# A change to a kernel

A Trainium2 kernel in raw Bass. Each change is traced through the code before it is run; then its result is given, and at the end why.

## The inputs

From the reference program:

~~~python
kernel_name = 'mk_vit_tower_postln_d4_tok_img768_r4_96759a'
~~~

The reference program's inputs, by name, type and shape:

~~~text
x: float32 [64, 64, 64, 3]
L0_tok_W: float32 [768, 192]
L0_tok_b: float32 [192]
L0_tok_pos_emb: float32 [16, 192]
L0_attn_w_attn: float32 [192, 576]
L0_attn_b_attn: float32 [576]
L0_attn_w_proj: float32 [192, 192]
L0_attn_b_proj: float32 [192]
L0_attn_rel_emb: float32 [511, 16]
L0_ffn_W1: float32 [768, 192]
L0_ffn_b1: float32 [768]
L0_ffn_W2: float32 [192, 768]
L0_ffn_b2: float32 [192]
L0_ffn_s_gelu: float32 []
L0_ffn_s_out: float32 []
L1_attn_qkv_weight: float32 [576, 192]
L1_attn_proj_weight: float32 [192, 192]
L1_ffn_qkv_w: float32 [192, 2304]
L1_ffn_qkv_b: float32 [2304]
L1_ffn_q_norm_w: float32 [64]
L1_ffn_q_norm_b: float32 [64]
L1_ffn_k_norm_w: float32 [64]
L1_ffn_k_norm_b: float32 [64]
L1_ffn_wg_w: float32 [192, 10]
L1_ffn_wg0_w: float32 [192, 2]
L1_ffn_wg1_w: float32 [192, 2]
L1_ffn_proj_w: float32 [768, 192]
L1_ffn_proj_b: float32 [192]
L2_attn_qkv_w: float32 [576, 192]
L2_attn_qkv_b: float32 [576]
L2_attn_grassman_scale: float32 []
L2_attn_conv_w: float32 [12, 24]
L2_attn_conv_b: float32 [12]
L2_attn_proj_w: float32 [192, 192]
L2_attn_proj_b: float32 [192]
L2_ffn_Wg: float32 [192, 8]
L2_ffn_bg: float32 [8]
L2_ffn_W1: float32 [8, 192, 768]
L2_ffn_b1: float32 [8, 768]
L2_ffn_W2: float32 [8, 768, 192]
L2_ffn_b2: float32 [8, 192]
L3_attn_sp_w: float32 [16, 192]
L3_attn_sp_b: float32 [16]
L3_attn_in_w: float32 [576, 192]
L3_attn_in_b: float32 [576]
L3_attn_out_w: float32 [192, 192]
L3_attn_out_b: float32 [192]
L3_attn_qw: float32 []
L3_ffn_router_w: float32 [192, 8]
L3_ffn_w_gate: float32 [8, 192, 192]
L3_ffn_w_up: float32 [8, 192, 192]
L3_ffn_w_down: float32 [8, 192, 192]
L3_ffn_ws_gate: float32 [192, 768]
L3_ffn_ws_up: float32 [192, 768]
L3_ffn_ws_down: float32 [768, 192]
L3_ffn_sg_w: float32 [192, 1]
L3_ffn_sg_b: float32 [1]
~~~

## The kernel

This version passes the check below. Parts that the changes do not touch are left out, as marked.

~~~python
import concourse.bass as bass
from concourse import mybir
from concourse.alu_op_type import AluOpType as ALU
from contextlib import ExitStack
import math
import numpy as np
FP32 = mybir.dt.float32
FP32R = mybir.dt.float32r
BF16 = mybir.dt.bfloat16
U32 = mybir.dt.uint32
ACT = mybir.ActivationFunctionType
AX = mybir.AxisListType
D = 192
SEQ = 16
IMAGES = 64
TOKENS = IMAGES * SEQ
P = 128
TILES = TOKENS // P
PAIRS = TILES // 2
H = 12
HD = D // H
WD = 64
KC = D // 2
KR = D - P
KB = KC + 1
GROUP = 32
NG = P // GROUP
# ... lines 28 to 33 left out
class Steps:
    def __init__(self, eng, sem, per=0, index=None, before=0):
        self.eng, self.sem, self.per, self.index, self.n, self.before = eng, sem, per, index, 0, before
    def link(self, ins):
        self.n += 1
        ins.then_inc(self.sem, 1)
        self.eng.wait_ge(self.sem, (0 if self.index is None else self.index * self.per) + self.n + self.before)
    def end(self):
        assert self.index is None or self.n == self.per, (self.n, self.per)
# ... lines 43 to 52 left out
    for _ in range(3):
# ... lines 54 to 56 left out
def at_least(eng, s, value):
    if not (isinstance(value, int) and value <= 0):
        eng.wait_ge(s, value)
# ... lines 60 to 71 left out
def vit_tower(nc, I, out, stop=99):
    ctx = ExitStack()
    with ctx:
        def sb(name, shape, dt=FP32):
            return ctx.enter_context(nc.sbuf_tensor(name, shape, dt))
        scratch = ExitStack()
        def local(name, shape, dt=FP32):
            return scratch.enter_context(nc.sbuf_tensor(name, shape, dt))
        of_phase = []
        def sem(name):
            of_phase.append(nc.alloc_semaphore(name))
            return of_phase[-1]
        def lasting(name):
            return ctx.enter_context(nc.semaphore(name))
# ... lines 86 to 90 left out
        PS = ctx.enter_context(nc.psum_tensor("PS", [P, 8, BANK], FP32))
        X = sb("X", [P, TILES, D])
# ... lines 93 to 104 left out
        S, PT = sb("S", [P, H, GROUP]), sb("PT", [P, H, GROUP])
        smax, rsum, rinv = sb("smax", [P, H]), sb("rsum", [P, H]), sb("rinv", [P, H])
        Y = sb("Y", [P, D])
        YT = sb("YT", [KB, 2, P])
# ... lines 109 to 155 left out
        ident, iota10, block01, half01, l2_scale, l3_qw, rel, moe_b1 = pack("lasting", ctx, (
            ("ident", (P,)), ("iota10", (10,)), ("block01", (GROUP,)), ("half01", (2,)), ("l2_scale", (3,)),
            ("l3_qw", (1,)), ("rel", (HD,)), ("moe_b1", (E, FC))))
        l2_qkv, l2_proj, mix_a, mix_b, moe_g = pack("l2", ctx, (
# ... lines 160 to 173 left out
        def landed(eng, *names):
            for n in names:
                s = loaded[n]
                eng.wait_ge(s, 32 if any(s is packs[m][2] for m in in_two) else 16)
        def keep_warm(pe, n, bank=7):
            for _ in range(n):
                pe.matmul(PS[:, bank, 0:(H + 2) * GROUP], identb[:], mask_block[:], start=True, stop=True, skip_group_check=True)
# ... lines 181 to 199 left out
            def _(sp):
                load(sp, "tok_w")
                load_patches(sp, 1)
                load_patches(sp, 3)
                load(sp, "l0")
                bias_rows(sp, in_two)
            @block.scalar
            def _(act):
                load_patches(act, 0)
                load(act, "front")
                load_patches(act, 2)
                load(act, "lasting")
# ... lines 212 to 272 left out
                def _(sp):
                    if split:
                        for j in range(2):
                            load_set(sp, j, j, split)
# ... lines 277 to 305 left out
                def _(act):
                    if transpose:
                        for m in range(PAIRS):
                            act.wait_ge(turned, m + 1)
                            act.activation(XT[0:KC, :, m * 2 * P:(m + 1) * 2 * P],
                                           PS[0:KC, m, :].rearrange("p (c n) -> p c n", c=2), ACT.Copy).then_inc(copied, 1)
                        act.wait_ge(copied, PAIRS)
# ... lines 313 to 333 left out
        def attention(name, wqkv, wproj, w_names, mask, causal_rel=False, head_norm=False, quantum=False, loads=()):
# ... lines 335 to 341 left out
            QKV, VB, SB, QVB, YB, TB, OB = range(7)
            nq = 2 if quantum else 1
            if head_norm:
# ... lines 345 to 348 left out
                with nc.Block() as block:
# ... lines 350 to 360 left out
                    def _(act):
                        for t in range(TILES):
                            act.wait_ge(s["cent"], t + 1)
                            act.activation(SQA[:, t], CNA[:, t], ACT.Square).then_inc(s["sqd"], 1)
                            if t < 2:
                                landed(act, "w_qkv")
                                act.activation(w_qkvh[:, t, VALUES:], w_qkv[:, t, VALUES:], ACT.Copy).then_inc(s["wh"], 1)
                    @block.gpsimd
                    def _(pool):
                        for c in range(2):
                            pool.wait_ge(s["wh"], c + 1)
                            pool.tensor_tensor(w_qkvl[:, c, VALUES:], w_qkv[:, c, VALUES:], w_qkvh[:, c, VALUES:],
                                               ALU.subtract).then_inc(s["wl"], 1)
                            pool.wait_ge(s["wl"], c + 1)
                    @block.vector
                    def _(dve):
                        st = Steps(dve, s["batch"])
                        for t in range(TILES):
                            qk = PS[:, t, 0:2 * D].rearrange("p (h d) -> p h d", d=HD)
# ... lines 380 to 383 left out
                        for half in range(2):
                            ts = slice(half * TILES // 2, (half + 1) * TILES // 2)
# ... lines 386 to 390 left out
                        for half in range(2):
                            ts = slice(half * TILES // 2, (half + 1) * TILES // 2)
# ... lines 393 to 399 left out
                    def _(pe):
                        landed(pe, *w_names)
                        for t in range(TILES):
                            for c in range(2):
                                last = pe.matmul(PS[:, QKV, t * HD:(t + 1) * HD], XT[:, c, t * P:(t + 1) * P],
                                                 wqkv[:, c, 2 * D:wv], start=(c == 0), stop=(c == 1), skip_group_check=True)
                        last.then_inc(s["sp"], 1)
                        keep_warm(pe, 24)
                    @block.scalar
                    def _(act):
                        landed(act, "l3_qw")
                        act.activation(mixw[:, 0:1], l3_qw[:], ACT.Exp, scale=-1.0).then_inc(s["qw"], 1)
# ... lines 412 to 433 left out
            with nc.Block() as block:
                @block.sync
                def _(sp):
                    for n in loads:
                        load(sp, n)
                @block.gpsimd
                def _(pool):
                    if head_norm:
                        for i in range(TILES):
                            cols = slice(i * SLICE, (i + 1) * SLICE)
                            pool.wait_ge(s["wh"], 3 + i)
                            pool.tensor_tensor(w_qkvl[:, :, cols], w_qkv[:, :, cols], w_qkvh[:, :, cols],
                                               ALU.subtract).then_inc(s["wl"], 1)
                        pool.wait_ge(s["wl"], 2 + TILES)
                @block.tensor
                def _(pe):
# ... lines 450 to 462 left out
                    def turn_output(i):
                        at_least(pe, s["yn"], i + 1)
                        for c in range(2):
                            last = pe.transpose(PS[0:KC, TB, c * P:(c + 1) * P], Y[:, c * KC:(c + 1) * KC], ident[:])
                        last.then_inc(s["yt"], 1)
                    def project_output(i):
                        at_least(pe, s["ytc"], i + 1)
                        at_least(pe, s["added"], i)
                        for c in range(2):
                            last = pe.matmul(PS[:, OB, 0:D], YT[:, c, :], wproj[:, c, :], start=(c == 0), stop=(c == 1))
                        last.then_inc(s["proj"], 1)
                    def score(i):
                        at_least(pe, s["qkt"], i + 1)
                        at_least(pe, s["expin"], i)
                        pe.matmul(PS[:, SB, 0:nh * GROUP], identb[:], mask[:, 0:nh * GROUP], start=True, stop=False,
                                  skip_group_check=True)
                        for h in range(nh):
                            for g in range(NG):
                                r = slice(g * GROUP, g * GROUP + HD)
                                last = pe.matmul(PS[g * GROUP:(g + 1) * GROUP, SB, h * GROUP:(h + 1) * GROUP],
                                                 QKT[r, h, :], QKT[r, nh + h, :], start=False, stop=True,
                                                 skip_group_check=True)
                        last.then_inc(s["score"], 1)
                    def turn(i, first, ahead):
# ... lines 487 to 501 left out
                        if quantum:
                            at_least(pe, s["qft"], i + 1)
                            at_least(pe, s["qadd"], i)
                            for g in range(NG):
                                r = slice(g * GROUP, (g + 1) * GROUP)
                                last = pe.matmul(PS[r, QVB, 0:D], QFT[r, :], X[r, i, :], start=True, stop=True,
                                                 skip_group_check=True)
# ... lines 509 to 527 left out
                def _(act):
# ... lines 529 to 551 left out
                    def output_out(i):
                        act.wait_ge(s["yt"], i + 1)
                        at_least(act, s["proj"], i)
                        act.activation(YT[0:KC, :, :], PS[0:KC, TB, 0:2 * P].rearrange("p (c n) -> p c n", c=2),
                                       ACT.Copy).then_inc(s["ytc"], 1)
                    def exponents(i):
# ... lines 558 to 615 left out
                            dve.scalar_tensor_tensor(xi, o, mixw[:, 1:2], xi, ALU.mult, ALU.add).then_inc(s["added"], 1)
                        else:
                            dve.tensor_tensor(xi, o, xi, ALU.add).then_inc(s["added"], 1)
# ... lines 619 to 634 left out
                        dve.tensor_tensor(S[:], sc_ps, spread(smax[:], GROUP), ALU.subtract).then_inc(s["expin"], 1)
# ... lines 636 to 680 left out
        def wide_attention():
# ... lines 682 to 692 left out
            with nc.Block() as block:
                @block.tensor
                def _(pe):
                    landed(pe, "w_proj", "w_projb")
                    def product(bank, i, block):
                        ts = slice(i * P, (i + 1) * P)
# ... lines 699 to 717 left out
                    def turn_output(i):
                        pe.wait_ge(k["yn"], i + 1)
                        for j in range(6):
                            last = pe.transpose(PS[:, 4 + j // 3, (j % 3) * P:(j % 3 + 1) * P], YW[:, j * P:(j + 1) * P], ident[:])
                        last.then_inc(k["yt"], 1)
                    def project_output(i):
                        pe.wait_ge(k["ytc"], i + 1)
                        for j in range(6):
                            pe.matmul(PS[:, 7, 0:D], YTW[:, j, :], w_proj[:, j, :], start=(j == 0), stop=False)
                        pe.matmul(PS[:, 7, 0:D], ones[:], w_projb[:], start=False, stop=True).then_inc(k["proj"], 1)
# ... lines 728 to 730 left out
                    for i in range(TILES):
                        pe.wait_ge(k["affine"], i * 4 + 4)
                        pe.wait_ge(k["vcopy"], i + 1)
                        pe.matmul(PS[:, 6, 0:H * GROUP], identb[:], mask_block[:, 0:H * GROUP], start=True, stop=False,
                                  skip_group_check=True)
                        for h in range(H):
                            for g in range(NG):
                                r = slice(g * GROUP, (g + 1) * GROUP)
                                for d in range(2):
                                    last = pe.matmul(PS[r, 6, h * GROUP:(h + 1) * GROUP], KW[r, i % 2, 2 * h + d, :],
                                                     KW[r, i % 2, 2 * H + 2 * h + d, :], start=False, stop=True,
                                                     skip_group_check=True)
# ... lines 743 to 746 left out
                        pe.wait_ge(k["pt"], i + 1)
# ... lines 748 to 752 left out
                        last.then_inc(k["pv"], 1)
# ... lines 754 to 756 left out
                    pe.wait_ge(k["added"], TILES - 1)
                    project_output(TILES - 1)
                @block.scalar
                def _(act):
                    landed(act, "w_affine")
                    def square(i):
                        if i < TILES:
                            for j in range(2):
                                act.wait_ge(k["qk"], 2 * i + j + 1)
                                at_least(act, k["var"], 2 * i + j - 1)
                                act.activation(SW[:, j * 2 * HB:(j + 1) * 2 * HB].rearrange("p (b n) -> p b n", b=2),
                                               PS[:, 2 * j:2 * j + 2, 0:HB], ACT.Square).then_inc(k["sq"], 1)
# ... lines 769 to 776 left out
                    def values_out(i):
                        if i < TILES:
                            act.wait_ge(k["v"], i + 1)
                            at_least(act, k["pv"], i)
                            act.activation(VW[:].rearrange("p (b n) -> p b n", b=2), PS[:, 6:8, 0:HB],
                                           ACT.Copy).then_inc(k["vcopy"], 1)
                    def output_out(i):
                        act.wait_ge(k["yt"], i + 1)
                        at_least(act, k["proj"], i)
                        act.activation(YTW[:].rearrange("p (b j) n -> p b (j n)", b=2), PS[:, 4:6, 0:3 * P],
                                       ACT.Copy).then_inc(k["ytc"], 1)
# ... lines 788 to 791 left out
                    for i in range(TILES):
                        act.wait_ge(k["expin"], i + 1)
                        act.activation(S[:], S[:], ACT.Exp, scale=WD ** -0.5).then_inc(k["expd"], 1)
# ... lines 795 to 801 left out
                def _(dve):
                    st = Steps(dve, k["dve"])
                    def variance(i):
                        if i < TILES:
                            for j in range(2):
                                dve.wait_ge(k["sq"], 2 * i + j + 1)
                                hs = slice(j * H, (j + 1) * H)
                                dve.tensor_reduce(wv[:, hs], SW[:, j * 2 * HB:(j + 1) * 2 * HB].rearrange("p (h d) -> p h d", d=WD),
                                                  AX.X, ALU.add).then_inc(k["var"], 1)
# ... lines 811 to 821 left out
                    def add_output(i):
                        dve.wait_ge(k["proj"], i + 1)
                        xi = X[:, i, :]
                        dve.tensor_tensor(xi, PS[:, 7, 0:D], xi, ALU.add).then_inc(k["added"], 1)
                    variance(0)
                    prepare(0)
                    for i in range(TILES):
# ... lines 829 to 832 left out
                        dve.tensor_tensor(S[:], sc_ps, spread(smax[:], GROUP), ALU.subtract).then_inc(k["expin"], 1)
                        variance(i + 1)
                        dve.wait_ge(k["expd"], i + 1)
                        at_least(dve, k["pv"], i)
                        dve.transpose(PT[:], S[:]).then_inc(k["pt"], 1)
                        st.link(dve.tensor_reduce(rsum[:], S[:], AX.X, ALU.add))
                        st.link(dve.reciprocal(rinv[:], rsum[:]))
                        st.link(dve.tensor_tensor(wi[:, 0:H], rinv[:], G[:, i, :], ALU.mult))
                        if i > 0:
                            add_output(i - 1)
                        prepare(i + 1)
                        dve.wait_ge(k["pv"], i + 1)
                        at_least(dve, k["yt"], i)
                        dve.tensor_tensor(YW[:].rearrange("p (b h d) -> p b h d", b=2, d=WD),
                                          PS[:, 4:6, 0:HB].rearrange("p b (h d) -> p b h d", d=WD),
                                          spread(wi[:, 0:H].rearrange("p (b h) -> p b h", b=2), WD), ALU.mult).then_inc(k["yn"], 1)
# ... lines 849 to 860 stand in the diff
            VA = local("VA", [P, TILES, D])
            tok = local("qr_tok", [P, TILES, 2 * D])
            rows_in = local("qr_in", [P, M, NM, M])
            A = local("qr_a", [P, NM, M, M])
            TV = local("qr_tv", [P, NM, M, M])
            T = local("qr_t", [P, NM * M * M])
            R = local("qr_dots", [P, NP, M, M])
            R2 = local("qr_squares", [P, M, NP, M])
# ... lines 869 to 890 stand in the diff
                    landed(pe, "l2_qkv")
                    for t in range(TILES):
                        for c in range(2):
                            last = pe.matmul(PS[:, t, 0:2 * D], XT[:, c, t * P:(t + 1) * P], l2_qkv[:, c, 0:2 * D],
                                             start=(c == 0), stop=(c == 1))
                        last.then_inc(k["qk"], 1)
                    for t in range(TILES):
                        pe.wait_ge(k["qkc"], t + 1)
                        for c in range(2):
# ... lines 900 to 905 stand in the diff
                        act.wait_ge(k["qk"], t + 1)
                        act.activation(tok[:, t, :], PS[:, t, 0:2 * D], ACT.Copy).then_inc(k["qkc"], 1)
# ... lines 908 to 941 stand in the diff
                    st.link(dve.memset(R[:], 0.0))
                    for n in range(M):
# ... lines 944 to 951 stand in the diff
                        t = T[:, 0:n].rearrange("p (c a b) -> p c a b", c=shape[0], a=shape[1])
                        st.link(dve.tensor_tensor(t, x, y, ALU.mult))
                        return t
                    def along(v, n):
                        return v.unsqueeze(2).to_broadcast([P, v.shape[1], n, v.shape[2]])
                    for j in range(M - 1):
                        m = M - j
                        x = A[:, :, j, j:M]
                        head = A[:, :, j, j]
                        cj = col[:, :, 0:m]
                        st.link(dve.tensor_tensor(cj, x, x, ALU.mult))
                        st.link(dve.tensor_reduce(tail[:], cj[:, :, 1:m], AX.X, ALU.add))
                        dve.tensor_tensor(sums[:], tail[:], cj[:, :, 0], ALU.add).then_inc(k["ss"], 1)
# ... lines 965 to 967 left out
                        dve.wait_ge(k["root"], j + 1)
# ... lines 969 to 979 left out
                        st.link(dve.tensor_reduce(wn, t, AX.X, ALU.add))
                        t = product(spread(wn, m), along(tv, n), (NM, n, m))
                        st.link(dve.tensor_tensor(d, d, t, ALU.subtract))
                    for j in reversed(range(M - 1)):
                        m = M - j
                        q, tq = A[:, 0:NP, j, j:M], TV[:, 0:NP, j, j:M]
                        h, th = A[:, NP:NM, j, j:M], TV[:, NP:NM, j, j:M]
                        d = R[:, :, j:M, j:M]
                        wl, wr = w[:, 0:NP, 0:m], w[:, NP:NM, 0:m]
                        t = product(d.rearrange("p c i n -> p c n i"), along(q, m), (NP, m, m))
# ... lines 990 to 1104 stand in the diff
                        xi = X[:, i, :]
                        dve.tensor_tensor(xi, PS[:, OB, 0:D], xi, ALU.add).then_inc(k["added"], 1)
                    less_maximum(0)
                    less_maximum(1)
                    for i in range(TILES):
                        dve.wait_ge(k["expd"], i + 1)
                        at_least(dve, k["pt"], i)
# ... lines 1112 to 1123 stand in the diff
                        if i > 1:
                            add_output(i - 2)
                    divide(TILES - 1)
                    add_output(TILES - 2)
                    add_output(TILES - 1)
                    dve.wait_ge(k["added"], TILES)
        def quantised_ffn():
            big = local("hidden", [P, FC, TOKENS])
            am, amt, diag, sc = local("am", [P, 2]), local("amt", [2, 1]), local("diag", [2, 2]), local("wscale", [P, 4])
            inv, both = local("wscale_inv", [P, 4]), local("wscale_both", [P, 1])
            w1q = local("ff_w1q", [KC, 2, FF], FP32R)
# ... lines 1135 to 1139 left out
            k = {n: sem("ff_" + n) for n in ("dve", "am", "amt", "diag", "scales", "w1b", "w1q", "w2b", "w2q", "hid", "gelu",
                                             "hb", "hq", "y", "yb", "yq", "zero", "xh", "xl", "done")}
            with nc.Block() as block:
                @block.gpsimd
                def _(pool):
                    pool.memset(am[:], 0.0).then_inc(k["zero"], 1)
                    pool.wait_ge(k["zero"], 1)
                    pool.memset(ones2[:], 1.0).then_inc(k["zero"], 1)
                    pool.wait_ge(k["zero"], 2)
                    pool.wait_ge(k["xh"], 1)
                    pool.tensor_tensor(xl[:], XT[0:KC, :, :], xh[:], ALU.subtract).then_inc(k["xl"], 1)
                    pool.wait_ge(k["xl"], 1)
                @block.tensor
                def _(pe):
                    landed(pe, "ident")
                    pe.wait_ge(k["am"], 2)
                    pe.transpose(PS[0:2, 7, 0:P], am[:], ident[:]).then_inc(k["amt"], 1)
# ... lines 1157 to 1181 left out
                def _(act):
                    landed(act, "ff_b1")
                    act.activation(xh[:], XT[0:KC, :, :], ACT.Copy).then_inc(k["xh"], 1)
                    def less_magic(dst, src, ready, count, done):
                        act.wait_ge(ready, count)
                        act.activation(dst, src, ACT.Copy, bias=-MAGIC).then_inc(done, 1)
# ... lines 1188 to 1190 left out
                    for n in range(2 * FC):
                        act.wait_ge(k["hid"], n + 1)
                        f = n // 2
                        act.activation(big[hidden_chunk(n)], PS[:, n % 4, :], ACT.Gelu,
                                       bias=ff_b1[:, f:f + 1], scale=sc[:, 0:1]).then_inc(k["gelu"], 1)
# ... lines 1196 to 1203 left out
                def _(dve):
# ... lines 1205 to 1207 left out
                    dve.tensor_reduce(am[0:KC, 0:1], ff_w1[:], AX.XY, ALU.max, apply_absolute_value=True).then_inc(k["am"], 1)
                    dve.tensor_reduce(am[:, 1:2], ff_w2[:], AX.XY, ALU.max, apply_absolute_value=True).then_inc(k["am"], 1)
                    dve.wait_ge(k["amt"], 1)
                    st.link(dve.tensor_reduce(amt[:], PS[0:2, 7, 0:P], AX.X, ALU.max))
                    dve.tensor_scalar(diag[:], ident[0:2, 0:2], amt[:], None, ALU.mult).then_inc(k["diag"], 1)
# ... lines 1213 to 1216 left out
                    def rounded(dst, src, n, low, done):
                        st.link(dve.tensor_scalar(dst, src, inv[0:dst.shape[0], n:n + 1], 127.0, ALU.mult, ALU.min))
                        dve.tensor_scalar(dst, dst, low, MAGIC, ALU.max, ALU.add).then_inc(done, 1)
# ... lines 1220 to 1226 left out
                    def add(m):
                        dve.wait_ge(k["yq"], m + 1)
                        xm = X[:, 2 * m:2 * m + 2, :]
                        dve.scalar_tensor_tensor(xm, fy[:, m, :].rearrange("p (t d) -> p t d", t=2), sc[:, 3:4], xm,
                                                 ALU.mult, ALU.add).then_inc(k["done"], 1)
# ... lines 1232 to 1247 left out
                def _(pe):
                    landed(pe, wname)
                    for t in range(TILES):
                        for c in range(2):
                            last = pe.matmul(PS[:, 7, t * ncol:(t + 1) * ncol], XT[:, c, t * P:(t + 1) * P], wg[:, c, :],
                                             start=(c == 0), stop=(c == 1), skip_group_check=True)
                    last.then_inc(k["logits"], 1)
                @block.gpsimd
                def _(pool):
                    if kind == "heads":
                        pool.wait_ge(k["token_high"], 1)
                        pool.tensor_tensor(x_low[:], XT[:], XH[0:KB], ALU.subtract).then_inc(k["token_low"], 1)
                        pool.wait_ge(k["token_low"], 1)
                @block.scalar
                def _(act):
                    if kind == "heads":
                        act.activation(XH[0:KB], XT[:], ACT.Copy).then_inc(k["token_high"], 1)
                    act.wait_ge(k["less"], 1)
                    act.activation(GA[:, :, 0:ncol], GL[:, :, 0:ncol], ACT.Exp).then_inc(k["exp"], 1)
# ... lines 1267 to 1337 left out
                def _(act):
                    act.wait_ge(k["gt"], 1)
                    for b in range(2):
                        act.activation(GT[:, b * BANK:(b + 1) * BANK], PS[0:E, b, :], ACT.Copy).then_inc(k["gtc"], 1)
                    act.wait_ge(k["gtc"], 2)
                @block.vector
                def _(dve):
                    dve.tensor_copy(GX[:, 0:E, :].rearrange("p e t -> p t e"), G[:, :, 0:E]).then_inc(k["gx"], 1)
                    dve.wait_ge(k["b"], 1)
                    for m in range(PAIRS):
                        xm = X[:, 2 * m:2 * m + 2, :]
                        dve.tensor_tensor(xm, PS[:, 2 + m, 0:2 * D].rearrange("p (t d) -> p t d", t=2), xm,
                                          ALU.add).then_inc(k["done"], 1)
                    dve.wait_ge(k["done"], PAIRS)
                    dve.wait_ge(k["gx"], 1)
# ... lines 1353 to 1398 left out
                def _(sp):
                    load_weights(sp, moe, k)
                @block.gpsimd
                def _(pool):
                    split_weights(pool, moe, k, parts)
# ... lines 1404 to 1494 left out
                def _(sp):
                    load_weights(sp, glu, k)
                @block.gpsimd
                def _(pool):
                    split_weights(pool, glu, k, parts)
# ... lines 1500 to 1606 left out
        def store():
            stored = sem("stored")
            with nc.Block() as block:
                @block.sync
                def _(sp):
                    sp.dma_start(out.rearrange("(t p) d -> p t d", p=P), X[:]).then_inc(stored, 16)
                    sp.wait_ge(stored, 16)
# ... lines 1614 to 1682 left out
def lay_out(a):
    f = np.float32
    def chunks(w, b=None):
        m = w.shape[1]
        r = np.zeros((KB, 2, m), f)
        r[:KC, 0], r[:KC, 1] = w[:KC], w[KC:]
        if b is not None:
            r[KC, 0] = b
        return r
# ... lines 1692 to 1703 left out
    same = (n % GROUP) // SEQ == j // SEQ
    off = -30000.0
    block = np.where(same, 0.0, off)
# ... lines 1707 to 1714 left out
    o["ff_w1"] = np.ascontiguousarray(a["L0_ffn_W1"].T.reshape(2, KC, FF).transpose(1, 0, 2))
    o["ff_b1"] = np.ascontiguousarray(a["L0_ffn_b1"].reshape(FC, P).T)
    o["ff_w2"] = rows(np.ascontiguousarray(a["L0_ffn_W2"].T))
    o["ff_b2"] = every(a["L0_ffn_b2"])
    o["ff_s"] = every(np.stack([np.reshape(a["L0_ffn_s_gelu"], ()), np.reshape(a["L0_ffn_s_out"], ())]))
    o["l1_qkv"] = chunks(a["L1_attn_qkv_weight"].T)
    o["l1_proj"] = chunks(a["L1_attn_proj_weight"].T)
    o["w_qkv"] = chunks(a["L1_ffn_qkv_w"], a["L1_ffn_qkv_b"])
    o["w_proj"] = rows(a["L1_ffn_proj_w"])
    o["w_projb"] = a["L1_ffn_proj_b"].reshape(1, D)
    o["w_gates"] = chunks(np.concatenate([a["L1_ffn_wg_w"], a["L1_ffn_wg1_w"], a["L1_ffn_wg0_w"]], 1))
# ... lines 1726 to 1732 stand in the diff
        m = np.zeros((H, SEQ, H, SEQ), f)
        for key in range(SEQ):
            m[:, key, :, key] = w.T
        return chunks(m.reshape(D, D), b)
    o["mix_a"] = mixing(a["L2_attn_conv_w"][:, :H], np.repeat(a["L2_attn_conv_b"], SEQ))
    o["mix_b"] = mixing(a["L2_attn_conv_w"][:, H:], None)
    o["moe_g"] = chunks(a["L2_ffn_Wg"], a["L2_ffn_bg"])
    o["moe_b2"] = a["L2_ffn_b2"]
    def first_weights(w):
        return np.concatenate([w[:P], np.concatenate([w[P:], w[P:]])], 1)
# ... lines 1743 to 1791 left out
~~~

## The check

Each version is built for the chip and then run in the instruction-level simulator with its race detector on. The run must end, and the outputs must be finite and agree with the reference within bounds. A version can fail by a data race, a semaphore race, a deadlock, NaN or inf, wrong values, a read of memory that it has not written, or a refusal by the build. The simulator fills memory that was never written with NaN and refuses most reads of bytes that still belong to an earlier tile. The race detector takes semaphore waits and drains, with what follows from them, as order. Queue order serves between TensorE's matmuls and transposes, except in the row-tile case below; on another engine it does not order a compute instruction's write after an earlier compute instruction's read, whatever the distance. It also counts as data races, when nothing orders them, two engines on one PSUM bank and 32-partition quadrant, reads included; two matmuls from different row tiles of one tiling mode into one bank and quadrant; and two Pool instructions in which different Q7 cores both read or both write the same 16 partitions, the cores being counted from each operand's start partition. A wait on an engine's compute instruction covers its earlier compute instructions. Most reads of SBUF or PSUM bytes last written under another tensor's name are refused, padding included.

## Change 1, to the kernel above

~~~diff
--- before.py
+++ after.py
@@ -849,12 +849,11 @@
                     add_output(TILES - 1)
                     dve.wait_ge(k["added"], TILES)
         def grassmann_attention():
-            k = {n: sem("gr_" + n) for n in ("qk", "qkc", "v", "vc", "to", "a", "perm", "dve", "ss", "root", "squares", "done", "qo",
+            k = {n: sem("gr_" + n) for n in ("qk", "qkc", "v", "vc", "a", "perm", "dve", "ss", "root", "squares", "soon", "done",
                                              "mixsum", "pad", "dt", "dtc", "mixed", "expin", "expd", "pt", "pv", "yn", "yt",
                                              "ytc", "proj", "added", "dve2")}
-            k["qb"] = [sem(f"gr_back_{m}") for m in range(2)]
-            there = nc.dram_tensor("heads_there", (TOKENS, 2 * D), FP32).ap()
-            back = nc.dram_tensor("dots_back", (TOKENS, D), FP32).ap()
+            k["to"] = [sem(f"gr_there_{m}") for m in range(PAIRS)]
+            there = nc.dram_tensor("heads_there", (2, TOKENS, D), FP32).ap()
             NP = H // 2
             NM = 2 * NP
             M = SEQ
@@ -869,22 +868,33 @@
             col = local("qr_col", [P, NM, M])
             w = local("qr_w", [P, NM, M])
             tail, sums, sign, step, den, root = (local("qr_" + n, [P, NM]) for n in ("tail", "sums", "sign", "step", "den", "root"))
-            D2 = tok.rearrange("p t c -> p (t c)")[:, 0:TILES * D].rearrange("p (t c) -> p t c", t=TILES)
-            def image_rows(ap, half, which, width):
-                o = which * 2 * width + half * width
-                return ap.rearrange("(b n) c -> b n c", n=SEQ)[:, :, o:o + width]
-            def load_heads(eng, which):
+            DT = local("DT", [KB, 2, TOKENS])
+            MX = local("MX", [P, 2, H, SEQ])
+            inverse = local("inverse", [P, 2, H])
+            PIECE = 4
+            ACT_HEADS = 4
+            def store_heads(eng, m):
+                ts = slice(2 * m, 2 * m + 2)
+                eng.wait_ge(k["qkc"], 2 * m + 2)
                 for half in range(2):
-                    eng.dma_start(rows_in[half * 64:(half + 1) * 64, :, which * NP:(which + 1) * NP, :].rearrange("b n c d -> b n (c d)"),
-                                  image_rows(there, half, which, KC)).then_inc(k["a"], 16)
-            def store_squares(eng, half):
-                eng.wait_ge(k["squares"], 1)
-                eng.dma_start(image_rows(back, half, 0, KC), R2[half * 64:(half + 1) * 64].rearrange(
-                    "b n c d -> b n (c d)")).then_inc(k["qo"], 16)
-            def load_squares(eng, m):
-                eng.wait_ge(k["qo"], 32)
-                ts = slice(m * TILES // 2, (m + 1) * TILES // 2)
-                eng.dma_start(D2[:, ts, :], back.rearrange("(t p) c -> p t c", p=P)[:, ts, :]).then_inc(k["qb"][m], 16)
+                    eng.dma_start(there[half].rearrange("(t p) c -> p t c", p=P)[:, ts, :],
+                                  tok[:, ts, half * D:(half + 1) * D]).then_inc(k["to"][m], 16)
+            def load_heads(eng, m):
+                n = IMAGES // PAIRS
+                eng.wait_ge(k["to"][m], 32)
+                for half in range(2):
+                    eng.dma_start(rows_in[half * IMAGES + m * n:half * IMAGES + (m + 1) * n].rearrange("b n c d -> b (n c d)"),
+                                  there[half].rearrange("(b n) c -> b (n c)", n=SEQ)[m * n:(m + 1) * n, :]).then_inc(k["a"], 16)
+            def piece(ap, q):
+                return ap[:, q * PIECE:(q + 1) * PIECE]
+            def square_source(q):
+                return R[:, :, q * PIECE:(q + 1) * PIECE, :].rearrange("p c n m -> p n c m")
+            def tokens_of(q):
+                return DT[0:KC, :, :].rearrange("k h (b n) -> k h b n", n=SEQ)[:, :, :, q * PIECE:(q + 1) * PIECE]
+            def turned_squares(q):
+                return PS[0:KC, q, :].rearrange("k (n h b) -> k h b n", n=PIECE, h=2)
+            MB, TB, OB = 4, 5, 6
+            YB = (7, 0)
             with nc.Block() as block:
                 @block.tensor
                 def _(pe):
@@ -900,6 +910,54 @@
                             last = pe.matmul(PS[:, t, 0:D], XT[:, c, t * P:(t + 1) * P], l2_qkv[:, c, 2 * D:],
                                              start=(c == 0), stop=(c == 1))
                         last.then_inc(k["v"], 1)
+                    landed(pe, "l2_proj", "ident", "mix_a")
+                    pe.wait_ge(k["vc"], TILES)
+                    pe.wait_ge(k["soon"], 1)
+                    keep_warm(pe, 24)
+                    for q in range(PIECE):
+                        pe.wait_ge(k["squares"], q + 1)
+                        for n in range(PIECE):
+                            last = pe.transpose(PS[0:KC, q, n * P:(n + 1) * P],
+                                                R2[:, q * PIECE + n].rearrange("p c m -> p (c m)"), ident[:])
+                        last.then_inc(k["dt"], 1)
+                    pe.wait_ge(k["pad"], 1)
+                    pe.wait_ge(k["dtc"], PIECE)
+                    def mix(i):
+                        if i < TILES:
+                            at_least(pe, k["expin"], i)
+                            for c in range(2):
+                                last = pe.matmul(PS[:, MB, 0:D], DT[:, c, i * P:(i + 1) * P], mix_a[:, c, :], start=(c == 0), stop=(c == 1))
+                            last.then_inc(k["mixed"], 1)
+                    def turn_output(i):
+                        pe.wait_ge(k["yn"], i + 1)
+                        for c in range(2):
+                            last = pe.transpose(PS[0:KC, TB, c * P:(c + 1) * P], Y[:, c * KC:(c + 1) * KC], ident[:])
+                        last.then_inc(k["yt"], 1)
+                    def project_output(i):
+                        pe.wait_ge(k["ytc"], i + 1)
+                        at_least(pe, k["added"], i)
+                        for c in range(2):
+                            last = pe.matmul(PS[:, OB, 0:D], YT[:, c, :], l2_proj[:, c, :], start=(c == 0), stop=(c == 1))
+                        last.then_inc(k["proj"], 1)
+                    mix(0)
+                    mix(1)
+                    keep_warm(pe, 6, 1)
+                    for i in range(TILES):
+                        pe.wait_ge(k["pt"], i + 1)
+                        at_least(pe, k["yn"], i - 1)
+                        for h in range(H):
+                            for g in range(NG):
+                                r = slice(g * GROUP, (g + 1) * GROUP)
+                                last = pe.matmul(PS[r, YB[i % 2], h * HD:(h + 1) * HD], PT[r, h, :], VA[r, i, h * HD:(h + 1) * HD],
+                                                 start=True, stop=True, skip_group_check=True)
+                        last.then_inc(k["pv"], 1)
+                        mix(i + 2)
+                        keep_warm(pe, 2, 1)
+                        if i > 0:
+                            turn_output(i - 1)
+                            project_output(i - 1)
+                    turn_output(TILES - 1)
+                    project_output(TILES - 1)
                 @block.scalar
                 def _(act):
                     for t in range(TILES):
@@ -908,34 +966,49 @@
                     for t in range(TILES):
                         act.wait_ge(k["v"], t + 1)
                         act.activation(VA[:, t, :], PS[:, t, 0:D], ACT.Copy).then_inc(k["vc"], 1)
-                    act.wait_ge(k["vc"], TILES)
-                    act.wait_ge(k["a"], 64)
-                    act.activation(A[:, 0:NP], rows_in[:, :, 0:NP, :].rearrange("p n c d -> p c d n"), ACT.Copy).then_inc(k["perm"], 1)
+                    act.wait_ge(k["a"], 2 * PAIRS * 16)
+                    act.activation(A[:, 0:ACT_HEADS], rows_in[:, :, 0:ACT_HEADS, :].rearrange("p n c d -> p c d n"),
+                                   ACT.Copy).then_inc(k["perm"], 1)
                     for j in range(M - 1):
                         act.wait_ge(k["ss"], j + 1)
                         act.activation(root[:], sums[:], ACT.Sqrt).then_inc(k["root"], 1)
                     act.wait_ge(k["done"], 1)
-                    act.activation(R2[:], R[:].rearrange("p c n m -> p n c m"), ACT.Square).then_inc(k["squares"], 1)
-                    store_squares(act, 1)
-                    load_squares(act, 1)
+                    for q in range(PIECE):
+                        act.activation(piece(R2, q), square_source(q), ACT.Square).then_inc(k["squares"], 1)
+                    landed(act, "l2_scale")
+                    for q in (2, 3):
+                        act.wait_ge(k["dt"], q + 1)
+                        act.activation(tokens_of(q), turned_squares(q), ACT.Copy, scale=l2_scale[0:KC, 0:1]).then_inc(k["dtc"], 1)
+                    def exponents(i):
+                        if i < TILES:
+                            act.wait_ge(k["expin"], i + 1)
+                            act.activation(MX[:, i % 2], MX[:, i % 2], ACT.Exp).then_inc(k["expd"], 1)
+                    def output_out(i):
+                        act.wait_ge(k["yt"], i + 1)
+                        at_least(act, k["proj"], i)
+                        act.activation(YT[0:KC, :, :], PS[0:KC, TB, 0:2 * P].rearrange("p (c n) -> p c n", c=2),
+                                       ACT.Copy).then_inc(k["ytc"], 1)
+                    exponents(0)
+                    for i in range(TILES):
+                        exponents(i + 1)
+                        if i > 0:
+                            output_out(i - 1)
+                    output_out(TILES - 1)
                 @block.gpsimd
                 def _(pool):
                     landed(pool, "mix_a", "mix_b")
                     pool.tensor_tensor(mix_a[:], mix_a[:], mix_b[:], ALU.add).then_inc(k["mixsum"], 1)
                     pool.wait_ge(k["mixsum"], 1)
+                    pool.memset(DT[KC:KB, :, :], 1.0).then_inc(k["pad"], 1)
+                    pool.wait_ge(k["pad"], 1)
                 @block.sync
                 def _(sp):
                     for m in range(PAIRS):
-                        sp.wait_ge(k["qkc"], 2 * m + 2)
-                        ts = slice(2 * m, 2 * m + 2)
-                        sp.dma_start(there.rearrange("(t p) c -> p t c", p=P)[:, ts, :], tok[:, ts, :]).then_inc(k["to"], 16)
-                    sp.wait_ge(k["to"], 64)
-                    load_heads(sp, 0)
-                    load_heads(sp, 1)
-                    store_squares(sp, 0)
-                    load_squares(sp, 0)
-                    sp.wait_ge(k["qb"][0], 16)
-                    sp.wait_ge(k["qb"][1], 16)
+                        store_heads(sp, m)
+                        if m > 0:
+                            load_heads(sp, m - 1)
+                    load_heads(sp, PAIRS - 1)
+                    sp.wait_ge(k["a"], 2 * PAIRS * 16)
                 @block.vector
                 def _(dve):
                     st = Steps(dve, k["dve"])
@@ -944,8 +1017,8 @@
                         dve.memset(R[:, :, n, n], 1.0).then_inc(k["dve"], 1)
                     st.n += M
                     dve.wait_ge(k["dve"], st.n)
-                    dve.wait_ge(k["a"], 64)
-                    st.link(dve.tensor_copy(A[:, NP:NM], rows_in[:, :, NP:NM, :].rearrange("p n c d -> p c d n")))
+                    dve.wait_ge(k["a"], 2 * PAIRS * 16)
+                    st.link(dve.tensor_copy(A[:, ACT_HEADS:NM], rows_in[:, :, ACT_HEADS:NM, :].rearrange("p n c d -> p c d n")))
                     dve.wait_ge(k["perm"], 1)
                     def product(x, y, shape):
                         n = math.prod(shape)
@@ -990,115 +1063,30 @@
                         st.link(dve.tensor_reduce(wl, t, AX.X, ALU.add))
                         t = product(spread(tq, m), along(wl, m), (NP, m, m))
                         st.link(dve.tensor_tensor(d, d, t, ALU.subtract))
+                        if j == 0:
+                            dve.sem_inc(k["soon"], 1)
                         t = product(d, along(h, m), (NP, m, m))
                         st.link(dve.tensor_reduce(wr, t, AX.X, ALU.add))
                         t = product(spread(wr, m), along(th, m), (NP, m, m))
                         st.link(dve.tensor_tensor(d, d, t, ALU.subtract))
                     dve.sem_inc(k["done"], 1)
-            DB, MB, TB, OB, YB = range(5)
-            DT = local("DT", [KB, 2, P])
-            MX = local("MX", [P, 2, H, SEQ])
-            inverse = local("inverse", [P, 2, H])
-            with nc.Block() as block:
-                @block.gpsimd
-                def _(pool):
-                    pool.memset(DT[KC:KB, :, :], 1.0).then_inc(k["pad"], 1)
-                    pool.wait_ge(k["pad"], 1)
-                @block.tensor
-                def _(pe):
-                    landed(pe, "l2_proj", "ident", "mix_a")
-                    pe.wait_ge(k["pad"], 1)
-                    keep_warm(pe, 10)
-                    def turn_squares(i):
-                        if i < TILES:
-                            at_least(pe, k["dtc"], i)
-                            for c in range(2):
-                                last = pe.transpose(PS[0:KC, DB, c * P:(c + 1) * P], D2[:, i, c * KC:(c + 1) * KC], ident[:])
-                            last.then_inc(k["dt"], 1)
-                    def mix(i):
-                        if i < TILES:
-                            pe.wait_ge(k["dtc"], i + 1)
-                            at_least(pe, k["expin"], i)
-                            for c in range(2):
-                                last = pe.matmul(PS[:, MB, 0:D], DT[:, c, :], mix_a[:, c, :], start=(c == 0), stop=(c == 1))
-                            last.then_inc(k["mixed"], 1)
-                    def turn_output(i):
-                        pe.wait_ge(k["yn"], i + 1)
-                        for c in range(2):
-                            last = pe.transpose(PS[0:KC, TB, c * P:(c + 1) * P], Y[:, c * KC:(c + 1) * KC], ident[:])
-                        last.then_inc(k["yt"], 1)
-                    def project_output(i):
-                        pe.wait_ge(k["ytc"], i + 1)
-                        at_least(pe, k["added"], i)
-                        for c in range(2):
-                            last = pe.matmul(PS[:, OB, 0:D], YT[:, c, :], l2_proj[:, c, :], start=(c == 0), stop=(c == 1))
-                        last.then_inc(k["proj"], 1)
-                    turn_squares(0)
-                    mix(0)
-                    turn_squares(1)
-                    mix(1)
-                    turn_squares(2)
-                    for i in range(TILES):
-                        pe.wait_ge(k["pt"], i + 1)
-                        at_least(pe, k["yn"], i - 1)
-                        for h in range(H):
-                            for g in range(NG):
-                                r = slice(g * GROUP, (g + 1) * GROUP)
-                                last = pe.matmul(PS[r, YB + i % 2, h * HD:(h + 1) * HD], PT[r, h, :], VA[r, i, h * HD:(h + 1) * HD],
-                                                 start=True, stop=True, skip_group_check=True)
-                        last.then_inc(k["pv"], 1)
-                        mix(i + 2)
-                        if i > 0:
-                            turn_output(i - 1)
-                        turn_squares(i + 3)
-                        keep_warm(pe, 2)
-                        if i > 0:
-                            project_output(i - 1)
-                    turn_output(TILES - 1)
-                    project_output(TILES - 1)
-                @block.scalar
-                def _(act):
-                    landed(act, "l2_scale")
-                    def squares_out(i):
-                        if i < TILES:
-                            act.wait_ge(k["dt"], i + 1)
-                            at_least(act, k["mixed"], i)
-                            act.activation(DT[0:KC, :, :], PS[0:KC, DB, 0:2 * P].rearrange("p (c n) -> p c n", c=2),
-                                           ACT.Copy, scale=l2_scale[0:KC, 0:1]).then_inc(k["dtc"], 1)
-                    def exponents(i):
-                        if i < TILES:
-                            act.wait_ge(k["expin"], i + 1)
-                            act.activation(MX[:, i % 2], MX[:, i % 2], ACT.Exp).then_inc(k["expd"], 1)
-                    def output_out(i):
-                        act.wait_ge(k["yt"], i + 1)
-                        at_least(act, k["proj"], i)
-                        act.activation(YT[0:KC, :, :], PS[0:KC, TB, 0:2 * P].rearrange("p (c n) -> p c n", c=2),
-                                       ACT.Copy).then_inc(k["ytc"], 1)
-                    squares_out(0)
-                    squares_out(1)
-                    exponents(0)
-                    squares_out(2)
-                    for i in range(TILES):
-                        exponents(i + 1)
-                        if i > 0:
-                            output_out(i - 1)
-                        squares_out(i + 3)
-                    output_out(TILES - 1)
-                @block.vector
-                def _(dve):
+                    landed(dve, "l2_scale")
+                    for q in (0, 1):
+                        dve.wait_ge(k["dt"], q + 1)
+                        dve.tensor_scalar(tokens_of(q), turned_squares(q), l2_scale[0:KC, 0:1], None, ALU.mult).then_inc(k["dtc"], 1)
                     landed(dve, "half01")
-                    st = Steps(dve, k["dve2"])
+                    st2 = Steps(dve, k["dve2"])
                     def less_maximum(i):
                         if i < TILES:
                             dve.wait_ge(k["mixed"], i + 1)
                             mx = PS[:, MB, 0:D].rearrange("p (h j) -> p h j", j=SEQ)
-                            st.link(dve.tensor_reduce(smax[:], mx, AX.X, ALU.max))
+                            st2.link(dve.tensor_reduce(smax[:], mx, AX.X, ALU.max))
                             dve.tensor_tensor(MX[:, i % 2], mx, spread(smax[:], SEQ), ALU.subtract).then_inc(k["expin"], 1)
                     def divide(i):
                         dve.wait_ge(k["pv"], i + 1)
                         at_least(dve, k["yt"], i)
                         dve.tensor_tensor(Y[:].rearrange("p (h d) -> p h d", d=HD),
-                                          PS[:, YB + i % 2, 0:D].rearrange("p (h d) -> p h d", d=HD),
+                                          PS[:, YB[i % 2], 0:D].rearrange("p (h d) -> p h d", d=HD),
                                           spread(inverse[:, i % 2], HD), ALU.mult).then_inc(k["yn"], 1)
                     def add_output(i):
                         dve.wait_ge(k["proj"], i + 1)
@@ -1112,12 +1100,12 @@
                         dve.tensor_scalar(S[:, :, 0:SEQ], MX[:, i % 2], half01[:, 0:1], None, ALU.mult).then_inc(k["dve2"], 1)
                         dve.tensor_scalar(S[:, :, SEQ:GROUP], MX[:, i % 2], half01[:, 1:2], None, ALU.mult).then_inc(k["dve2"], 1)
                         dve.tensor_reduce(rsum[:], MX[:, i % 2], AX.X, ALU.add).then_inc(k["dve2"], 1)
-                        st.n += 3
-                        dve.wait_ge(k["dve2"], st.n - 1)
+                        st2.n += 3
+                        dve.wait_ge(k["dve2"], st2.n - 1)
                         at_least(dve, k["pv"], i)
                         dve.transpose(PT[:], S[:]).then_inc(k["pt"], 1)
-                        dve.wait_ge(k["dve2"], st.n)
-                        st.link(dve.reciprocal(inverse[:, i % 2], rsum[:]))
+                        dve.wait_ge(k["dve2"], st2.n)
+                        st2.link(dve.reciprocal(inverse[:, i % 2], rsum[:]))
                         if i > 0:
                             divide(i - 1)
                         less_maximum(i + 2)
@@ -1726,7 +1714,8 @@
     o["w_affine"] = np.stack([np.tile(a[k].reshape(2, GROUP)[d], NG) for k in (
         "L1_ffn_q_norm_w", "L1_ffn_q_norm_b", "L1_ffn_k_norm_w", "L1_ffn_k_norm_b") for d in range(2)], 1)
     o["iota10"] = np.broadcast_to(np.arange(10, dtype=f), (P, 10))
-    o["l2_qkv"] = chunks(a["L2_attn_qkv_w"].T, a["L2_attn_qkv_b"])
+    by_half = np.concatenate([np.arange(2 * D).reshape(2, 2, KC).transpose(1, 0, 2).reshape(-1), np.arange(2 * D, 3 * D)])
+    o["l2_qkv"] = chunks(a["L2_attn_qkv_w"].T[:, by_half], a["L2_attn_qkv_b"][by_half])
     o["l2_proj"] = chunks(a["L2_attn_proj_w"].T, a["L2_attn_proj_b"])
     o["l2_scale"] = np.concatenate([every(a["L2_attn_grassman_scale"]), np.zeros((P, 2), f)], 1)
     def mixing(w, b):
~~~

### Trace

1. The diff, in order:
   - Semaphores: "to" becomes four, "soon" is new, "qo" and `qb` go. DRAM `there` becomes (2, TOKENS, D), and `back` goes.
   - `D2` goes. `DT` grows to [97, 2, 1024]. New helpers: `store_heads`, `piece`, `square_source`, `tokens_of`, `turned_squares`; `load_heads` is rewritten. Banks become MB 4, TB 5, OB 6, YB (7, 0).
   - PE: both blocks merge; transposes go to banks 0-3, warm-ups to 7 and then 1.
   - ACT: four heads of `A`, four squares, copies for q = 2, 3, then the tile loop.
   - Pool: the pad memset moves up. SP: stores and loads interleave.
   - DVE: eight heads of `A`, `soon`, copies for q = 0, 1, `st2`, YB indexed.
   - Host: `by_half` permutes `l2_qkv` and its bias.

2. Do the permuted columns match the new rows? `arange(384).reshape(2,2,96).transpose(1,0,2)` gives q 0..95, k 192..287, q 96..191, k 288..383. So `tok[:, ts, 0:192]` holds q heads 0-5, then k heads 0-5, and the second half holds heads 6-11. `rows_in` has 12 columns c of 16: c 0-5 is q and 6-11 is k, as NP = 6 demands. Values stay at columns 384 and up, and the bias uses the same index of length 576. The layout holds.

3. Head DMAs. m = 0: SP waits qkc 2, stores tiles 0-1 of both halves, `to[0]` 32. m = 1: stores wait qkc 4, then `load_heads(0)` waits `to[0]` ≥ 32, which only both full stores can give. It reads images 0..15, tokens 0..255, exactly tiles 0-1, and writes partitions 0..15 and 64..79. The last load, m = 3, takes images 48..63 into partitions 48..63 and 112..127. Source and destination are both [16, 3072], contiguous. `a` reaches 8·16 = 128, and every wait asks 2·4·16 = 128. The Trainium skill's DMA page warns that partial completions of two DMAs can fill a count; asking for the full total avoids that.

4. `A`: ACT writes heads 0..3, DVE 4..11, disjoint. DVE waits its own link and `perm` 1 before the QR loop reads either. The removed `act.wait_ge(k["vc"], TILES)` guarded `VA`; PE now waits vc 8 itself before reading `VA` or reusing any bank after the value matmuls. Closed there.

5. `soon` fires once, at j == 0, after a linked subtraction. `keep_warm(pe, 24)` writes bank 7 columns 0..447; ACT's last V read of bank 7 is covered by vc 8. `done` follows the final linked subtraction, so ACT's squares read a finished `R`.

6. Squares. q = 0: ACT writes `R2[:, 0:4]` from `R[:, :, 0:4, :]`, shape [128, 4, 6, 16] on both sides. PE waits squares 1 and makes four transposes [128, 96] to [96, 128] at columns 0, 128, 256, 384 of bank 0: exactly 2 KiB. q = 3 fills bank 3 after squares 4. Column index is n·128 + h·64 + b, since partitions of `R` are half·64 + image. `"k (n h b) -> k h b n"` gives [96, 2, 64, 4], and `tokens_of(q)` gives token b·16 + 4q + n in half h, the same shape. Row k = c·16 + m in half h is head 6h + c and key m, the row order of `mix_a`. The values go where they belong.

7. Do PE and the readers share a bank? DVE waits dt 1 and 2 and reads banks 0 and 1; ACT waits dt 3 and 4 and reads 2 and 3. PE meanwhile writes only later banks. Next, PE waits dtc 4; two engines give two increments each, so 4 means all four copies are done, whatever their order. The interleaved writes of DT by the two engines touch different bytes. Each copy has one PSUM tensor input and an fp32 SBUF output; the [96, 1] scale is covered by `landed`.

8. `DT` row 96 comes from Pool's memset at start partition 96. PE waits pad 1, and Pool waited `mixsum` 1 before that memset, so this also covers the summed `mix_a`. `mix` reads 97 partitions, all written. The bias row of chunk 1 is zero in `mix_a`, as `chunks` leaves it.

9. Loop, first trips. mix(0) in bank 4; mix(1) waits expin 1, after DVE's reads of bank 4. Warm-up bank 1 was released by dtc 4. i = 0: pt 1, pv into bank 7. Could queue order be insufficient between the 24 full-array matmuls and these row-tiled ones? `pt` follows expd, expin and mixed, and mixed comes from a PE instruction after the warm-ups: ordered by semaphores. i = 1: pv into bank 0, whose DVE read ended before dtc 4. i = 2: bank 7 again after yn 1, DVE's division. In the middle, i = 5 waits yn 4, i.e. `divide(3)` from bank 0. The last, i = 7, waits yn 6, `divide(5)`.

10. A cycle in the merged queues? At i = 1 PE does pv 2, mix(3) (expin 3, from DVE i = 0), then waits yn 1 (DVE `divide(0)`, needs pv 1), then ytc 1. ACT reaches `output_out(0)` after expin 3, available. DVE i = 1 then waits mixed 4, already issued before `turn_output`. At i = 2 `project_output(1)` waits added 1; DVE reaches `add_output(0)` after mixed 5, which PE gave earlier in that trip. At the tail, `turn_output(7)` waits yn 8 from `divide(7)`, which waits pv 8 and yt 7; `project_output(7)` waits added 7 from `add_output(6)`. No cycle.

11. Reuse: `MX[i % 2]` is rewritten by `less_maximum(i + 2)` after `wait_ge(k["dve2"], st2.n)` covered its three readers. `S` is held by pt, `PT` by pv, `Y` by yt, `YT` by proj. TB is rewritten only after the previous `project_output` waited ytc. `st2` counts its own semaphore and begins at 0, and `st` is unused afterwards. The name `q`, an access pattern in the QR loop, is rebound to an integer before its use.

12. Space: DT grows by 7 KiB per partition; this phase's printed locals come to about 90 KiB. The remaining allocations are left out, so no total is formed. The semaphore count rises by one.

13. Weighing: no fault was found. The riskiest new access is bank reuse by pv and the warm-ups after the turned squares, closed by `pe.wait_ge(k["dtc"], PIECE)` and, for bank 7, by the pt chain. Next is the pairwise DRAM handoff, closed by `wait_ge(k["to"][m], 32)`. The forecast is a pass, with the unseen allocation as the main residue.

Verdict before the run: it passes the check (chance of passing: 88 in 100).

### Result

The version passed the check. It also gave the right result on a Trainium2 chip.

## Why change 1 passed

A near version failed with a data race:

~~~text
RaceCondition: Serialization hazard (Pool instruction with Q7 core 6 writing SBUF partitions 96-111 then Pool instruction with Q7 core 0 writing SBUF partitions 96-111): the earlier instruction is Pool instruction #28 and engine Pool is only synchronized with Pool instructions through #27 when the current instruction issues; two Q7 cores both reading, or both writing, the same 16 SBUF partitions at the same time can corrupt data and hang the Pool engine (seen on trn2 hardware). Make the Pool engine wait for the earlier instruction's completion before it issues the current one.
Earlier instruction:
[cut]
~~~

From that version to this one:

~~~diff
--- before.py
+++ after.py
@@ -999,6 +999,6 @@
                     landed(pool, "mix_a", "mix_b")
                     pool.tensor_tensor(mix_a[:], mix_a[:], mix_b[:], ALU.add).then_inc(k["mixsum"], 1)
+                    pool.wait_ge(k["mixsum"], 1)
                     pool.memset(DT[KC:KB, :, :], 1.0).then_inc(k["pad"], 1)
-                    pool.wait_ge(k["mixsum"], 1)
                     pool.wait_ge(k["pad"], 1)
                 @block.sync
~~~

The easiest place to break is on Pool. The change moves the pad memset out of a later block and puts it straight behind `pool.tensor_tensor(mix_a[:], mix_a[:], mix_b[:], ALU.add)`.

`mix_a` starts at partition 0 and, with `KB` = 97 rows, reaches partition 96. Core 6 therefore writes in 96-111. `DT[KC:KB, :, :]` starts at partition 96, so core 0 writes there. The two tensors share no bytes, but two Q7 cores would write the same 16 partitions.

The line that keeps this right is `pool.wait_ge(k["mixsum"], 1)`, placed between the two instructions. The near version has the same wait after the memset. The message names exactly that pair: core 6, then core 0, both writing partitions 96-111, with Pool synchronized only through #27 when #28 is the earlier instruction.

The deciding rule comes from the message. The Trainium skill's GPSIMD page supports it: consecutive Pool instructions are no barrier between Q7 cores. The previous kernel also waited on `mixsum`, and had its memset in a later block.

Elsewhere, `pe.wait_ge(k["dtc"], PIECE)` releases banks 0 to 3 before the tile loop. `eng.wait_ge(k["to"][m], 32)` orders each pair's DRAM stores before its loads.

The trace in hindsight. The forecast was right. Step 8 came nearest to the deciding place: it cited the `mixsum` wait before the memset, but only to show that `pad` also covers the summed `mix_a`. The two cores meeting on partitions 96-111 were never tested, so the sharpest Pool risk was passed over. The bank, DRAM and loop reasoning in steps 3, 7, 9 and 10 recounts correctly. The open doubt of step 12 about unseen allocations is settled by the result: the build accepted the space. That step's figures, 7 KiB growth and one more semaphore, hold.

To carry over. When a Pool instruction is moved next to another, map each operand's partitions to Q7 cores from its own start partition, even for unrelated tensors. If different cores would write the same 16 partitions, check that a wait on the earlier instruction stands before the later one.
